# A change to a kernel

A Trainium2 kernel in raw Bass. Each change is traced through the code before it is run; then its result is given, and at the end why.

## The inputs

From the reference program:

~~~python
kernel_name = 'mk_prb_d2_jaxref_r8_92b0a2'
~~~

The reference program's inputs, by name, type and shape:

~~~text
L0_attn_x: float32 [1, 2048, 128]
L0_attn_norm_weight: float32 [128]
L0_attn_Wk: float32 [64, 128]
L0_attn_Wv: float32 [128, 128]
L0_attn_Wq: float32 [64, 128]
L0_attn_eta: float32 [64]
L0_attn_Wout: float32 [128, 128]
L0_ffn_w_gate: float32 [128, 16]
L0_ffn_w_noise: float32 [128, 16]
L0_ffn_W1: float32 [16, 128, 256]
L0_ffn_b1: float32 [16, 256]
L0_ffn_W2: float32 [16, 256, 128]
L0_ffn_b2: float32 [16, 128]
L1_attn_wq: float32 [1, 128, 128]
L1_attn_wk: float32 [1, 128, 128]
L1_attn_wv: float32 [1, 128, 128]
L1_attn_wo: float32 [128, 128]
L1_ffn_w1_w: float32 [512, 128]
L1_ffn_w1_s: float32 [512]
L1_ffn_w2_w: float32 [512, 128]
L1_ffn_w2_s: float32 [512]
L1_ffn_h1_w: float32 [512, 512]
L1_ffn_h1_s: float32 [512]
L1_ffn_h2_w: float32 [512, 512]
L1_ffn_h2_s: float32 [512]
L1_ffn_w3_w: float32 [128, 512]
L1_ffn_w3_s: float32 [128]
~~~

## The kernel

This version passes the check below. Parts that the changes do not touch are left out, as marked.

~~~python
from contextlib import ExitStack
import numpy as np
import concourse.bass as bass
from concourse import mybir
ALU = mybir.AluOpType
ACT = mybir.ActivationFunctionType
# ... lines 7 to 12 stand in the diff
F = 64
HALF = 16
S = T // HALF
L = 2 * HALF
W = S - 1
SH = S // 2 + 1
N = float(F * D)
BANK = 512
EPS_LN, EPS_RMS, ETA_MIN = 1e-5, 1e-6, 1e-6
# ... lines 22 to 31 stand in the diff
R_Z = R_R + (R_R - R_D)
R_END = R_Z + 1
SCAN = R_X - R_N + 1
def shape_constants():
    c = np.zeros((P, C_END), np.float32)
# ... lines 37 to 39 left out
    c[:, C_ONES:C_ONES + P] = 1.0
    return c
class Order:
    def __init__(self, engine, semaphore):
        self.engine, self.semaphore, self.n, self.offset = engine, semaphore, 0, 0
    def did(self, instruction):
        instruction.then_inc(self.semaphore, 1)
        self.n += 1
        return self.n
    def need(self, n):
        self.engine.wait_ge(self.semaphore, n + self.offset)
def program(nc, a, out):
    with ExitStack() as ctx:
        def sb(name, shape, dt=F32):
            return ctx.enter_context(nc.sbuf_tensor(name, shape, dt))
        def sem(name):
            return ctx.enter_context(nc.semaphore(name))
        x = sb("x", [P, NT, D])
        xn = sb("xn", [P, NT, D])
        xT = sb("xT", [P, T])
        con = sb("con", [P, C_END])
        ident = con[:, C_ID:C_ID + P]
        ones = con[:, C_ONES:C_ONES + P]
        wkT = sb("wkT", [P, F])
        wvT = sb("wvT", [P, D])
        wqT = sb("wqT", [P, F])
        woutT = sb("woutT", [P, D])
        normw = sb("normw", [P, 1])
        etac = sb("etac", [P, 1])
        w1e = sb("w1e", [P, EH])
        w2e = sb("w2e", [P, 2, D])
        b1e = sb("b1e", [P, 2])
        b2e = sb("b2e", [P, D])
        st = sb("st", [P, NT, 6])
        mv = sb("mv", [P, NT, 2])
# ... lines 75 to 80 stand in the diff
            at[0] += n
            return arena[:, at[0] - n:at[0]]
        wturn, wswap, wskip, wvT2, wo, WVO, s3 = (take(P) for _ in range(7))
        w1T, w2T, w3T = (take(HID) for _ in range(3))
        w3T = w3T.rearrange("p (m e) -> p m e", m=HT4)
        s1, s2, sh1, sh2, s1h, s12 = (take(HT4) for _ in range(6))
        a_tab = at[0]
        HT = take(2 * T).rearrange("p (h t) -> p h t", h=2)
        cosT, sinT = arena[:, a_tab:a_tab + T], arena[:, a_tab + T:a_tab + 2 * T]
        a_blocks = at[0]
# ... lines 91 to 93 left out
        VT = take(T + HALF)
# ... lines 95 to 124 left out
        a_oj = at[0]
# ... lines 126 to 131 left out
        KF = OJf[0:F, 0:T]
        MS, MQ, DIAG = OJf[0:F, 2 * T:2 * T + D], OJf[0:F, 2 * T + D:2 * T + 2 * D], OJf[:, 2 * T + 2 * D:2 * T + 3 * D]
        MT = OJf[:, 2 * T + 3 * D:2 * T + 3 * D + F]
        g_ = OJf[:, 2 * T + 4 * D:2 * T + 4 * D + 16]
        vt, dv_, d2, sp_ = (g_[:, i:i + 1] for i in range(4))
        kt, su, rs, r2, mean, var, sd, rinv_ = (g_[0:F, i:i + 1] for i in range(4, 12))
        b_at = [a_blocks]
# ... lines 139 to 157 stand in the diff
            sem(n) for n in ("dve_order", "dve_order2", "act_order", "pool_order", "loop_order"))
        var_ready, sd_ready = sem("var_ready"), sem("sd_ready")
        xr_ready, xn_ready, set_once = sem("xr_ready"), sem("xn_ready"), sem("set_once")
        xrt_done, xrt_act, xrt_dve = sem("xrt_done"), sem("xrt_act"), sem("xrt_dve")
        k_done, v_done, kphi_act, vt_ready, vx_ready = sem("k_done"), sem("v_done"), sem("kphi_act"), sem("vt_ready"), sem("vx_ready")
        eta_set, k_ready, ku_ready, ku_act = sem("eta_set"), sem("k_ready"), sem("ku_ready"), sem("ku_act")
        vgram_done, vgram_act, gram_done, gram_act, gram_dve, lanes_done, lanes_act = (
            sem(n) for n in ("vgram_done", "vgram_act", "gram_done", "gram_act", "gram_dve", "lanes_done", "lanes_act"))
        xnt_done, xnt_act, eh_done, eh_act, eo_done, eo_act = (sem(n) for n in ("xnt_done", "xnt_act", "eh_done", "eh_act", "eo_done", "eo_act"))
        q_done, qphi_act, q_ready, xres_ready = sem("q_done"), sem("qphi_act"), sem("q_ready"), sem("xres_ready")
        last_done, last_act, mrow_ready, neg_done, neg_act = (sem(n) for n in ("last_done", "last_act", "mrow_ready", "neg_done", "neg_act"))
        vc_ready, oj_ready, b_ready, sb_ready, rows_set, outer_ready = (
            sem(n) for n in ("vc_ready", "oj_ready", "b_ready", "sb_ready", "rows_set", "outer_ready"))
        ssq_ready, sigma_ready, w_ready, h_ready = sem("ssq_ready"), sem("sigma_ready"), sem("w_ready"), sem("h_ready")
        wts_ready, wcol_done, uw_ready, mw_done, mw_act = (sem(n) for n in ("wts_ready", "wcol_done", "uw_ready", "mw_done", "mw_act"))
        c0_ready, shift_done, agree_ready, count_done, flag_set = (sem(n) for n in ("c0_ready", "shift_done", "agree_ready", "count_done", "flag_set"))
        ao_done, x1_ready = sem("ao_done"), sem("x1_ready")
        token_ready, state_ready, pred_done, d2_ready, ss_done, s_ready = (
            sem(n) for n in ("token_ready", "state_ready", "pred_done", "d2_ready", "ss_done", "s_ready"))
# ... lines 177 to 183 stand in the diff
            sem(n) for n in ("wvo_done", "wvo_act", "turn_done", "skip_done", "skip_act", "rope_dve", "turned_dve", "turned_pool"))
        v1_done, v1_act = sem("v1_done"), sem("v1_act")
        s_done, bias_ready, p_ready, pt_done, pt_act, pt_dve, pv_done, pv_read = (
            sem(n) for n in ("s_done", "bias_ready", "p_ready", "pt_done", "pt_act", "pt_dve", "pv_done", "pv_read"))
        z_done, tanh_ready, hA_ready = sem("z_done"), sem("tanh_ready"), sem("hA_ready")
# ... lines 189 to 194 stand in the diff
        def groups_of(t):
            before = sum((u + 4) // 4 for u in range(t))
            return [(before + k, c, min(4, t + 1 - c)) for k, c in enumerate(range(0, t + 1, 4))]
        NU = HT4 * T // ZC
        counts = [3] * 8 + [2] * 4 + [0] * 5
        GATE_TILE = [list(range(sum(counts[:t]), sum(counts[:t + 1]))) for t in range(NT + 1)]
        GATE_BANK = [(6, 3, 2)[k] for n in counts for k in range(n)]
        GATE_AFTER = [max([w for w in range(u) if GATE_BANK[w] == GATE_BANK[u]], default=None) for u in range(NU)]
        assert len(GATE_BANK) == NU
        V_RUNS = [(b, s0, min(26, S - s0)) for b, s0 in zip((7, 2, 3, 5, 6), range(0, S, 26))]
        KU_RUNS = [(b, c0, min(15, SH - c0)) for b, c0 in zip((4, 7, 0, 1, 2), range(0, SH, 15))]
        K2 = BANK // HALF
        BLOCKS = [(slice(0, HALF), slice(0, L)), (slice(HALF, L), slice(HALF, L))]
# ... lines 208 to 210 left out
        out_dram = out.rearrange("b (n p) d -> p (b n) d", p=P)
        @block.sync
        def _(sp):
            for c in range(4):
                sp.dma_start(x[:, 4 * c:4 * c + 4, :], x_dram[:, 4 * c:4 * c + 4, :]).then_inc(x_in[c], 16)
            sp.dma_start(normw[:], a["L0_attn_norm_weight"].rearrange("(d o) -> d o", o=1)).then_inc(early_in, 16)
            sp.dma_start(etac[0:F, :], a["L0_attn_eta"].rearrange("(d o) -> d o", o=1)).then_inc(eta_in, 16)
            sp.dma_start(etac[F:P, :], a["L0_attn_eta"].rearrange("(d o) -> d o", o=1)).then_inc(eta_in, 16)
            sp.dma_start(w1e[:], a["L0_ffn_W1"][EXPERT]).then_inc(moe_in, 16)
            sp.dma_start(w2e[:], a["L0_ffn_W2"][EXPERT].rearrange("(k p) o -> p k o", p=P)).then_inc(moe_in, 16)
            sp.dma_start(b1e[:], a["b1_by_partition"][EXPERT]).then_inc(moe_in, 16)
            sp.dma_start(b2e[:], a["L0_ffn_b2"][EXPERT:EXPERT + 1, :].broadcast_to([P, D])).then_inc(moe_in, 16)
            sp.dma_start(wqT[:], a["WqT"]).then_inc(late_in, 16)
            sp.dma_start(woutT[:], a["WoutT"]).then_inc(late_in, 16)
            for dst, n in ((wturn, "w_turn"), (wswap, "w_swap"), (wskip, "w_skip"), (wvT2, "wv_T"), (wo, "L1_attn_wo"), (w1T, "w1_T"), (w2T, "w2_T"),
                           (w3T, "w3_T"), (s1, "s1"), (s2, "s2"), (sh1, "sh1"), (sh2, "sh2")):
                sp.dma_start(dst, a[n]).then_inc(small_in, 16)
            sp.dma_start(s3, a["L1_ffn_w3_s"].rearrange("(o d) -> o d", o=1).broadcast_to([P, D])).then_inc(small_in, 16)
# ... lines 229 to 245 stand in the diff
            mm, tr = nc.tensor.matmul, nc.tensor.transpose
            pe.wait_ge(early_in, 16 * 4)
            for n in range(NT):
                pe.wait_ge(xr_ready, n + 1)
                i = tr(PS[:, n // 4, (n % 4) * P:(n % 4 + 1) * P], XR[:, n, :], ident)
# ... lines 251 to 254 left out
            for b, c in enumerate(range(0, SH * HALF, BANK)):
                n = min(BANK, SH * HALF - c)
                for hf in range(2):
                    t0 = hf * (T - SH * HALF)
# ... lines 259 to 263 left out
            for ch in range(4):
                mm(bank(ch), wvT[:, :], xrT[:, ch * BANK:(ch + 1) * BANK], start=True, stop=True).then_inc(v_done, 1)
            pe.wait_ge(late_in, 32)
            pe.wait_ge(vt_ready, 2)
            for hf in range(2):
                for b in range(2):
                    ch = 2 * hf + b
# ... lines 271 to 273 left out
            def values_gram(r):
                b, s0, cnt = V_RUNS[r]
                pe.wait_ge(vt_ready, min((s0 + cnt) * HALF // BANK, 3) + 1)
                pe.wait_ge(vx_ready, (s0 + cnt - 1) * HALF // BANK + 1)
# ... lines 278 to 351 left out
            mm(PS[0:1, 4, 1:2], agree[0:W - 1, :], con[0:W - 1, C_ONES:C_ONES + 1], start=True, stop=True).then_inc(count_done, 1)
            def general():
                with pe.Fori(0, T) as t:
# ... lines 355 to 357 left out
                    mm(PS[:, 1, 0:D], ones, DIAG, start=True, stop=True).then_inc(pred_done, 1)
                    pe.wait_ge(d2_ready, t + 1)
                    mm(PS[:, 2, 0:1], ones, d2, start=True, stop=True).then_inc(ss_done, 1)
                    pe.wait_ge(rows_ready, t + 1)
                    mm(PS[:, 3, 0:1], ones[0:F, :], rs, start=True, stop=True).then_inc(sum_done, 1)
                    pe.wait_ge(sq_rows_ready, t + 1)
                    mm(PS[:, 3, 1:2], ones[0:F, :], r2, start=True, stop=True).then_inc(sq_done, 1)
                pe.wait_ge(state_ready, T + 1)
                tr(PS[:, 0, 0:F], MS, con[0:F, C_ID:C_ID + F]).then_inc(gmt_done, 1)
                pe.wait_ge(gmt_act, 1)
                mm(PS[0:F, 7, 0:D], MT, woutT[:, :], start=True, stop=True).then_inc(gmw_done, 1)
# ... lines 369 to 378 left out
            def normed(c):
# ... lines 380 to 382 left out
                if c >= 2:
                    pe.wait_ge(xt2_act, c - 1)
# ... lines 385 to 387 left out
            def projected(c):
                b = 4 * (c % 2)
                xc = xT[:, c * BANK:(c + 1) * BANK]
                pe.wait_ge(xt2_act, c + 1)
# ... lines 392 to 394 left out
                mm(bank(b + 2), wturn, xc, start=True, stop=True).then_inc(turn_done, 1)
                mm(bank(b + 3), wswap, xc, start=True, stop=True).then_inc(turn_done, 1)
                mm(bank(b + 1), wskip, xc, start=True, stop=True).then_inc(skip_done, 1)
            def values(c):
                b = (0, 4, 1, 5)[c]
                pe.wait_ge(*((xt2_act, c + 3) if c < 2 else (skip_act, 2 * c + 2)))
                for n in range(4 * c, 4 * c + 4):
                    i = mm(PS[:, b, (n % 4) * P:(n % 4 + 1) * P], xT[:, n * P:(n + 1) * P], WVO, start=True, stop=True)
                i.then_inc(v1_done, 1)
            pe.wait_ge(x1_ready, 4)
# ... lines 405 to 409 left out
                if c < 2:
                    normed(c + 2)
            for c in range(4):
                values(c)
            def gated(u):
# ... lines 415 to 422 stand in the diff
                    pe.wait_ge(skip_act, t // 2 + 2)
                    pe.wait_ge(turned_dve, t // 4 + 1)
                    pe.wait_ge(turned_pool, t // 4 + 1)
                    pe.wait_ge(v1_act, t // 4 + 1)
                before = groups_of(t - 1) if t else []
                for k, (gi, c, cnt) in enumerate(groups_of(t)):
                    if k == len(before) and k:
                        pe.wait_ge(hA_ready, max([u for u in range(NU) if GATE_BANK[u] == k], default=-1) + 1)
# ... lines 431 to 433 left out
                    i = mm(PS[:, k, 0:cnt * P], qT1[:, t * P:(t + 1) * P], kT1[:, c * P:(c + cnt) * P], start=True, stop=not last)
                    if last:
                        i = mm(PS[:, k, (cnt - 1) * P:cnt * P], ident, con[:, C_CAUSAL:C_CAUSAL + P], start=False, stop=True)
# ... lines 437 to 444 left out
            def weighted(t, gi, c, cnt):
# ... lines 446 to 449 left out
                if c == 0 and t:
                    pe.wait_ge(pv_read, t)
# ... lines 452 to 455 left out
            for t in range(NT + 1):
# ... lines 457 to 461 left out
                if t < NT:
# ... lines 463 to 466 left out
                for u in GATE_TILE[t][0:1]:
                    gated(u)
                for k, g in enumerate(groups):
                    weighted(t - 1, *g)
                    if k + 2 < len(groups):
# ... lines 472 to 502 stand in the diff
            o = Order(act, act_order)
            act.dma_start(con[:], a["shape_constants"]).then_inc(early_in, 16)
            act.dma_start(wkT[:], a["WkT"]).then_inc(early_in, 16)
            act.dma_start(wvT[:], a["WvT"]).then_inc(early_in, 16)
# ... lines 507 to 510 left out
            for b in range(2):
                act.wait_ge(xrt_done, b + 1)
                f(xrT[:, b * BANK:(b + 1) * BANK], bank(b), ACT.Copy, scale=normw[:, 0:1]).then_inc(xrt_act, 1)
            for h, (c0, c1) in enumerate(((0, BANK), (BANK, SH * HALF))):
# ... lines 515 to 517 left out
                f(KE[:, c0:c1], KE[:, c0:c1], ACT.Exp, scale=-1.0).then_inc(kphi_act, 1)
# ... lines 519 to 523 left out
            for h, (c0, c1, d0) in enumerate(((0, K2, 0), (K2, SH, K2 - 1))):
# ... lines 525 to 527 left out
                f(KU[:, c0:c1, 1, 0:HALF], KU[:, c0:c1, 0, 0:HALF], ACT.Copy, scale=etac[:, 0:1]).then_inc(ku_act, 1)
                f(KU[:, d0:c1 - 1, 1, HALF:L], KU[:, d0 + 1:c1, 0, 0:HALF], ACT.Copy, scale=etac[:, 0:1]).then_inc(ku_act, 1)
            f(QE, QE, ACT.Exp, scale=-1.0).then_inc(qphi_act, 1)
# ... lines 531 to 552 left out
            for b, (r0, cnt, behind) in enumerate(LANE_RUNS):
                act.wait_ge(lanes_done, b + 1)
                src = PS[0:W, b, 0:cnt * 3 * L].rearrange("p (j q t) -> p q j t", q=3, t=L)
# ... lines 556 to 561 left out
            for ch in range(4):
                act.wait_ge(xnt_done, ch + 1)
                f(xT[:, ch * BANK:(ch + 1) * BANK], bank(ch), ACT.Copy).then_inc(xnt_act, 1)
# ... lines 565 to 578 left out
            for j in range(L):
                if 20 <= j < 24:
                    ch = j - 20
# ... lines 582 to 593 left out
            def general():
# ... lines 595 to 602 left out
                for h0 in (0, F):
                    f(MW[h0:h0 + F, :], PS[0:F, 7, 0:D], ACT.Copy).then_inc(gmw_act, 1)
# ... lines 605 to 607 left out
            def normed(c):
                for n in range(4 * c, 4 * c + 2):
                    f(xn[:, n, :], x[:, n, :], ACT.Identity, scale=lnt[:, 1, n:n + 1], bias=lnt[:, 6, n:n + 1]).then_inc(xn2_act, 1)
            act.wait_ge(shift_ready, 1)
            def transposed(c):
                act.wait_ge(xt2_done, c + 1)
                f(xT[:, c * BANK:(c + 1) * BANK], bank(4 * (c % 2)), ACT.Copy).then_inc(xt2_act, 1)
# ... lines 615 to 617 left out
            for c in range(4):
# ... lines 619 to 623 left out
                cols = slice(c * BANK, (c + 1) * BANK)
                act.wait_ge(skip_done, c + 1)
                f(qT1[0:ROT, cols], PS[0:ROT, b + 1, :], ACT.Copy).then_inc(skip_act, 1)
                f(kT1[0:ROT, cols], PS[ROT:P, b + 1, :], ACT.Copy).then_inc(skip_act, 1)
            for c in range(4):
                act.wait_ge(v1_done, c + 1)
                f(V1[:, 4 * c:4 * c + 4, :].rearrange("p n d -> p (n d)"), bank((0, 4, 1, 5)[c]), ACT.Copy).then_inc(v1_act, 1)
            def tanh(u):
# ... lines 632 to 634 left out
                if u >= 3:
                    act.wait_ge(hA_ready, u - 2)
                f(TH[u % 3], PS[:, GATE_BANK[u], 0:ZC], ACT.Tanh, scale=s1h[:, u % HT4:u % HT4 + 1]).then_inc(tanh_ready, 1)
# ... lines 638 to 643 left out
            for t in range(NT + 1):
                copies = turned_back(t - 1) if t else iter(())
                next(copies, None)
                if t < NT:
# ... lines 648 to 650 left out
                    for k, (gi, c, cnt) in enumerate(groups_of(t)):
                        if k == 2:
                            next(copies, None)
                        f(Pr[t % 2][:, c * P:(c + cnt) * P], PS[:, k, 0:cnt * P], ACT.Exp,
                          scale=1.0 / D, bias=nbs[:, t:t + 1], accum_out=rsums[:, gi:gi + 1]).then_inc(p_ready, 1)
                for _ in copies:
# ... lines 657 to 668 stand in the diff
            o = Order(pool, pool_order)
            nc.gpsimd.memset(VX[:, :, HALF:HALF + 1], 1.0).then_inc(set_once, 1)
            nc.gpsimd.memset(VT[:, T:T + HALF], 0.0).then_inc(set_once, 1)
            nc.gpsimd.memset(KU[:, SH - 1, :, HALF:L], 0.0).then_inc(set_once, 1)
            nc.gpsimd.memset(SG, 0.0).then_inc(set_once, 1)
# ... lines 674 to 683 left out
            for ch in range(4):
                pool.wait_ge(vt_ready, ch + 1)
                nc.gpsimd.tensor_copy(VX[:, 32 * ch:32 * ch + 32, 0:HALF], VT[:, ch * BANK:(ch + 1) * BANK].rearrange("p (s i) -> p s i", i=HALF)).then_inc(vx_ready, 1)
            pool.wait_ge(qphi_act, 2)
            tt(QT, QT, QE, ALU.add).then_inc(q_ready, 1)
            pool.wait_ge(rows_set, 3)
            for dst, a_, b_ in ((tmpC, M2, KD), (tmpD, MR, FD)):
                for js, ts in BLOCKS:
                    x_, y_ = lane[:, a_, js], lane[:, b_, ts]
                    sh = [W, js.stop - js.start, ts.stop - ts.start]
                    tt(dst[:, js, ts], x_.unsqueeze(2).broadcast_to(sh), y_.unsqueeze(1).broadcast_to(sh), ALU.mult).then_inc(outer_ready, 1)
            pool.wait_ge(vc_ready, 2)
            for j in range(L - 2):
                n = L - 2 - j
                tt(OJ[j], CC[:, 0, j + 1, j + 2:L].unsqueeze(1).broadcast_to([W, n, n]), VC[:, j, j + 1:L - 1].unsqueeze(2).broadcast_to([W, n, n]),
                   ALU.mult).then_inc(oj_ready, 1)
            xf, xnf = x[:, :, :].rearrange("p n d -> p (n d)"), xn[:, :, :].rearrange("p n d -> p (n d)")
            pool.wait_ge(xn_ready, NT)
            n = o.did(tt(xf, xf, xnf, ALU.add))
            pool.wait_ge(eo_act, 4)
            o.need(n)
# ... lines 705 to 714 stand in the diff
            o = Order(dve, dve_order)
            did, need = o.did, o.need
            R = [lane[:, i, :] for i in range(12)]
            def last():
                need(o.n)
            def statistics(h):
# ... lines 721 to 729 left out
                v.tensor_scalar(lnt[:, 1, 8 * h:8 * h + 8], mv[:, 8 * h:8 * h + 8, 1], 1.0 + EPS_RMS, EPS_RMS * EPS_LN, ALU.mult, ALU.add).then_inc(var_ready, 1)
            def rms_normed(h):
# ... lines 732 to 734 left out
                for n in range(8 * h, 8 * h + 8):
                    v.tensor_scalar(XR[:, n, :], x[:, n, :], mv[:, n, 0:1], lnt[:, 1, n:n + 1], ALU.subtract, ALU.mult).then_inc(xr_ready, 1)
# ... lines 737 to 745 left out
            for b in range(2, 4):
                dve.wait_ge(xrt_done, b + 1)
                v.tensor_scalar(xrT[:, b * BANK:(b + 1) * BANK], bank(b), normw[:, 0:1], None, ALU.mult).then_inc(xrt_dve, 1)
# ... lines 749 to 754 left out
            def values(ch):
                dve.wait_ge(v_done, ch + 1)
                v.tensor_copy(VT[:, ch * BANK:(ch + 1) * BANK], bank(ch)).then_inc(vt_ready, 1)
            def keys(h):
# ... lines 759 to 761 left out
                v.scalar_tensor_tensor(out=KU[:, c0:c1, 0, 0:HALF], in0=z, scalar=0.0, in1=KE[:, c0 * HALF:c1 * HALF].rearrange("p (c i) -> p c i", i=HALF),
                                       op0=ALU.max, op1=ALU.add).then_inc(k_ready, 1)
# ... lines 764 to 774 left out
            for n in range(NT):
                v.tensor_scalar(xn[:, n, :], x[:, n, :], mv[:, n, 0:1], lnt[:, 0, n:n + 1], ALU.subtract, ALU.mult).then_inc(xn_ready, 1)
# ... lines 777 to 916 left out
            def general():
# ... lines 918 to 924 left out
                with dve.Fori(0, T) as t:
# ... lines 926 to 940 left out
                    v.tensor_reduce(rs, MS, AX.X, ALU.add).then_inc(rows_ready, 1)
# ... lines 942 to 946 left out
                    v.tensor_tensor_reduce(out=MQ, in0=MS, in1=MS, scale=1.0, scalar=0.0, op0=ALU.mult, op1=ALU.add, accum_out=r2).then_inc(sq_rows_ready, 1)
                    dve.wait_ge(sq_done, t + 1)
                    v.tensor_scalar(var, PS[0:F, 3, 1:2], 1.0 / N, EPS_LN, ALU.mult, ALU.add).then_inc(var_s_ready, 1)
# ... lines 950 to 954 left out
                dve.wait_ge(state_ready, T + 1)
            general_path(dve, general)
            o2 = Order(dve, dve_order2)
            did, need = o2.did, o2.need
            dve.wait_ge(xres_ready, 1)
            for b in range(4):
                xb = x[:, 4 * b:4 * b + 4, :].rearrange("p n d -> p (n d)")
                dve.wait_ge(ao_done, b + 1)
                v.tensor_tensor(xb, xb, bank(4 + b), ALU.add).then_inc(x1_ready, 1)
# ... lines 964 to 966 left out
                dve.wait_ge(x1_ready, b + 1)
# ... lines 968 to 973 left out
            v.tensor_scalar(lnt[:, 0, :], mv[:, :, 1], EPS_LN, None, ALU.add).then_inc(var2_ready, 1)
            dve.wait_ge(small_in, 16 * 13)
            v.tensor_scalar(s1h, s1, 0.5, None, ALU.mult).then_inc(scales_ready, 1)
            v.scalar_tensor_tensor(out=s12, in0=s1, scalar=0.5, in1=s2, op0=ALU.mult, op1=ALU.mult).then_inc(scales_ready, 1)
# ... lines 978 to 980 left out
            def normed(c):
                for n in range(4 * c + 2, 4 * c + 4):
                    v.tensor_scalar(xn[:, n, :], x[:, n, :], mv[:, n, 0:1], lnt[:, 1, n:n + 1], ALU.subtract, ALU.mult).then_inc(xn2_dve, 1)
            normed(0)
            normed(1)
            dve.wait_ge(tab_in, 32)
            for c in range(4):
                b = 4 * (c % 2)
                cols = slice(c * BANK, (c + 1) * BANK)
                if c >= 2:
                    dve.wait_ge(turned_pool, c - 1)
                    dve.wait_ge(turned_dve, c - 1)
                dve.wait_ge(turn_done, 2 * c + 1)
                v.tensor_tensor(TURN[c % 2][:, 0, :], bank(b + 2), cosT[:, cols], ALU.mult).then_inc(rope_dve, 1)
                dve.wait_ge(turn_done, 2 * c + 2)
                v.tensor_tensor(TURN[c % 2][:, 1, :], bank(b + 3), sinT[:, cols], ALU.mult).then_inc(rope_dve, 1)
                if c < 2:
                    normed(c + 2)
                dve.wait_ge(rope_dve, 2 * c + 2)
                v.tensor_tensor(qT1[ROT:P, cols], TURN[c % 2][0:ROT, 0, :], TURN[c % 2][0:ROT, 1, :], ALU.add).then_inc(turned_dve, 1)
            def gate(u):
                m, c = u % HT4, u // HT4
# ... lines 1003 to 1011 stand in the diff
                        dve.wait_ge(pt_done, gi + 1)
                        v.tensor_copy(PT[t % 2][:, c * P:(c + cnt) * P], PS[:, 5, 0:cnt * P]).then_inc(pt_dve, 1)
                        yield
            for t in range(NT + 1):
                if t < NT:
                    groups = groups_of(t)
                    for k, (gi, c, cnt) in enumerate(groups):
                        dve.wait_ge(s_done, gi + 1)
                        i = did(v.tensor_reduce(mxb[:, gi:gi + 1], PS[:, k, 0:cnt * P], AX.X, ALU.max))
                    need(i)
                    g0, g1 = groups[0][0], groups[-1][0]
                    top = mxb[:, g0:g1 + 1]
                    if g1 > g0:
                        need(did(v.tensor_reduce(mxs[:, t:t + 1], top, AX.X, ALU.max)))
                        top = mxs[:, t:t + 1]
                    v.tensor_scalar(nbs[:, t:t + 1], top, -1.0 / D, None, ALU.mult).then_inc(bias_ready, 1)
                copies = turned_back(t - 1) if t else iter(())
                for _ in copies:
# ... lines 1030 to 1035 stand in the diff
                    total = rsums[:, g0:g0 + 1]
                    if g1 > g0:
                        total = rsum[:, t - 1:t]
                        need(did(v.tensor_reduce(total, rsums[:, g0:g1 + 1], AX.X, ALU.add)))
                    need(did(v.reciprocal(rinv[:, t - 1:t], total)))
                    dve.wait_ge(pv_done, t)
                    v.scalar_tensor_tensor(out=x[:, t - 1, :], in0=PS[:, 7, ((t - 1) % 4) * D:((t - 1) % 4 + 1) * D], scalar=rinv[:, t - 1:t],
# ... lines 1043 to 1056 stand in the diff
def rotary_tables():
    freqs = np.power(np.float32(10000.0), -np.arange(ROT // 2, dtype=np.float32) / np.float32(ROT // 2))
    angle = (np.arange(T, dtype=np.float32)[None, :] * freqs[:, None]).astype(np.float32)
    cos, sin = np.cos(angle).astype(np.float32), np.sin(angle).astype(np.float32)
    return np.concatenate([cos] * 4), np.concatenate([-sin, sin] * 2)
def kernel(**inputs):
# ... lines 1063 to 1067 left out
    arrays.update({n: given[m].T for n, m in TRANSPOSED.items()})
    arrays.update({n: given[m].reshape(-1, P).T for n, m in BY_PARTITION.items()})
# ... lines 1070 to 1073 left out
    for n, cols in (("w_turn", dims[:ROT]), ("w_swap", np.roll(dims[:ROT], ROT // 2)), ("w_skip", dims[ROT:])):
# ... lines 1075 to 1083 left out
~~~

## The check

Each version is built for the chip and then run in the instruction-level simulator with its race detector on. The run must end, and the outputs must be finite and agree with the reference within bounds. A version can fail by a data race, a semaphore race, a deadlock, NaN or inf, wrong values, a read of memory that it has not written, or a refusal by the build. The simulator fills memory that was never written with NaN and refuses most reads of bytes that still belong to an earlier tile.

## Change 1, to the kernel above

~~~diff
--- before.py
+++ after.py
@@ -7,6 +7,7 @@
 AX = mybir.AxisListType
 F32 = mybir.dt.float32
 I32 = mybir.dt.int32
+F16 = mybir.dt.float16
 P = 128
 T, D = 2048, 128
 NT = T // P
@@ -22,10 +23,12 @@
 EXPERT = 1
 EH = 256
 HID = 512
-TOLERANCE = 2.0 ** -8
+TOLERANCE = 2.0 ** -12
 HT4 = HID // P
 ROT = 64
 ZC = 256
+LOW = 2.0 ** 11
+LIMIT = 2.0 ** 15
 C_ID, C_CAUSAL, C_ONES, C_END = 0, 128, 256, 384
 RW = L + 2
 R_N, R_0, R_CD, R_D, R_G, R_T, R_Q, R_B, R_R, R_E, R_X = range(L, L + 11)
@@ -75,6 +78,7 @@
         lnt = sb("lnt", [P, 7, NT])
         mxb = sb("mxb", [P, 40])
         rsums = sb("rsums", [P, 40])
+        small = sb("small", [P, 40])
         arena = sb("arena", [P, 45000])
         at = [0]
         def take(n):
@@ -139,19 +143,35 @@
         def second(n):
             b_at[0] += n
             return arena[:, b_at[0] - n:b_at[0]]
-        h1T, h2T = (second(HT4 * HID).rearrange("p (k o) -> p k o", k=HT4) for i in range(2))
+        w1H, w1L, w2H, w2L = (second(HID // 2).bitcast(F16) for _ in range(4))
+        w3H, w3L = (second(HID // 2).bitcast(F16).rearrange("p (m e) -> p m e", m=HT4) for _ in range(2))
+        h1H, h1L, h2H, h2L = (second(HT4 * HID // 2).bitcast(F16).rearrange("p (k o) -> p k o", k=HT4) for _ in range(4))
+        xH, xL = (second(T // 2).bitcast(F16) for _ in range(2))
         qT1, kT1 = second(T), second(T)
         V1 = second(T).rearrange("p (n e) -> p n e", n=NT)
-        hA, hB = (second(HT4 * T).rearrange("p (m t) -> p m t", m=HT4) for _ in range(2))
+        hAf, hBf = second(HT4 * T), second(HT4 * T)
+        (hAH, hAL), (hBH, hBL) = ((h[:, i * HT4 * T // 2:(i + 1) * HT4 * T // 2].bitcast(F16).rearrange("p (m t) -> p m t", m=HT4) for i in range(2))
+                                  for h in (hAf, hBf))
         Pr = [second(T) for _ in range(2)]
         PT = [second(T), xn[:, :, :].rearrange("p n d -> p (n d)")]
-        assert b_at[0] <= at[0] <= 45000, (b_at, at)
-        TH = [hB[:, 3, ZC * i:ZC * (i + 1)] for i in range(3)]
-        ZG = hB[:, 3, 3 * ZC:4 * ZC]
-        TURN = [hB[:, c, 0:2 * BANK].rearrange("p (k t) -> p k t", k=2) for c in range(2)]
+        assert max(b_at[0], at[0]) <= 45000, (b_at, at)
+        TURN = [hBf[:, T * c:T * c + 2 * BANK].rearrange("p (k t) -> p k t", k=2) for c in range(2)]
+        xd = hBf[:, T + 2 * BANK:T + 3 * BANK]
+        h1S, h2S = (hBf[:, c:c + HT4 * HID].rearrange("p (k o) -> p k o", k=HT4) for c in (2 * T, 0))
+        WC = [hBf[:, T + HID * i:T + HID * (i + 1)] for i in range(2)]
+        gate_ = [hBf[:, 3 * T + ZC * i:3 * T + ZC * (i + 1)] for i in range(8)]
+        TH, ZA, ZG, zd = gate_[0:3], gate_[3:6], gate_[6], gate_[7]
+        FP, RP = ([q[:, BANK * i:BANK * (i + 1)] for i in range(4)] for q in (qT1, kT1))
+        fin, ysc = V1, Pr[0]
+        h1G, h2G = (q.rearrange("p (k o) -> p k o", k=HT4) for q in (qT1, kT1))
+        gA, gB, gC, gz = (hAf[:, T * i:T * (i + 1)].rearrange("p (m t) -> p m t", m=HT4) for i in range(4))
+        gT = hBf[:, 0:T].rearrange("p (m t) -> p m t", m=HT4)
+        s12a, tern, ends = small[:, 0:HT4], small[:, 4:15], small[:, 16:16 + 3 * HT4]
+        sums, reach, tmax, top_, ends_ok, fits = small[:, 28:30], small[:, 30:32], small[:, 32:33], small[:, 33:34], small[:, 34:35], small[:, 35:36]
         mxs, nbs, rsum, rinv = (lnt[:, i, :] for i in range(2, 6))
         PS = ctx.enter_context(nc.psum_tensor("PS", [P, 8, BANK], F32))
         flag = sb("flag", [1, 1], I32)
+        fits_flag = sb("fits_flag", [1, 1], I32)
         x_in = [sem(f"x_in{c}") for c in range(4)]
         early_in, eta_in, moe_in, late_in = sem("early_in"), sem("eta_in"), sem("moe_in"), sem("late_in")
         dve_order, dve_order2, act_order, pool_order, loop_order = (
@@ -177,7 +197,7 @@
         rows_ready, sum_done, sq_rows_ready, sq_done, var_s_ready, sd_s_ready = (
             sem(n) for n in ("rows_ready", "sum_done", "sq_rows_ready", "sq_done", "var_s_ready", "sd_s_ready"))
         gmt_done, gmt_act, gmw_done, gmw_act = (sem(n) for n in ("gmt_done", "gmt_act", "gmw_done", "gmw_act"))
-        tab_in, small_in, h_in = sem("tab_in"), sem("small_in"), sem("h_in")
+        tab_in, small_in, h_in = sem("tab_in"), sem("small_in"), [sem(f"h_in{i}") for i in range(2)]
         var2_ready, sd2_ready, shift_ready, xn2_act, xn2_dve, xt2_done, xt2_act = (
             sem(n) for n in ("var2_ready", "sd2_ready", "shift_ready", "xn2_act", "xn2_dve", "xt2_done", "xt2_act"))
         wvo_done, wvo_act, turn_done, skip_done, skip_act, rope_dve, turned_dve, turned_pool = (
@@ -189,6 +209,11 @@
         g1_done, g1_act, g2_done, g2_act, y_done, out_ready = (
             sem(n) for n in ("g1_done", "g1_act", "g2_done", "g2_act", "y_done", "out_ready"))
         scales_ready = sem("scales_ready")
+        w16_ready, xl_ready, gate_low, wc_ready, tern_ready, rest_ready, low_ready, pool2_order = (
+            sem(n) for n in ("w16_ready", "xl_ready", "gate_low", "wc_ready", "tern_ready", "rest_ready", "low_ready", "pool2_order"))
+        sums_ready, sums_done, fits_ready, fits_done, fits_set = (sem(n) for n in ("sums_ready", "sums_done", "fits_ready", "fits_done", "fits_set"))
+        gw_in, gz_done, gt_ready, ga_ready, gh_done, gb_ready, gy_done, gy_read, net_order = (
+            sem(n) for n in ("gw_in", "gz_done", "gt_ready", "ga_ready", "gh_done", "gb_ready", "gy_done", "gy_read", "net_order"))
         out_sem = sem("out_sem")
         def bank(b, rows=P, cols=BANK):
             return PS[0:rows, b, 0:cols]
@@ -229,17 +254,24 @@
             sp.wait_ge(eo_done, 4)
             for i, n in enumerate(("cos", "sin")):
                 sp.dma_start((cosT, sinT)[i], a[n]).then_inc(tab_in, 16)
-            sp.wait_ge(x1_ready, 1)
-            for dst, n in ((h1T, "h1_T"), (h2T, "h2_T")):
-                sp.dma_start(dst, a[n]).then_inc(h_in, 16)
+            sp.wait_ge(x1_ready, 4)
+            sp.dma_start(h1S, a["h1_T"]).then_inc(h_in[0], 16)
+            sp.wait_ge(turned_dve, 4)
+            sp.wait_ge(turned_pool, 4)
+            sp.dma_start(h2S, a["h2_T"]).then_inc(h_in[1], 16)
             for c in range(4):
                 sp.wait_ge(out_ready, c + 1)
-                sp.dma_start(out_dram[:, 4 * c:4 * c + 4, :], x[:, 4 * c:4 * c + 4, :]).then_inc(out_sem, 16)
+                sp.dma_start(out_dram[:, 4 * c:4 * c + 4, :], fin[:, 4 * c:4 * c + 4, :]).then_inc(out_sem, 16)
             sp.wait_ge(out_sem, 64)
         def general_path(engine, run):
             engine.wait_ge(flag_set, 1)
             agreed = engine.value_load(flag[0:1, 0:1], min_val=0, max_val=1)
             with engine.If(agreed == 0):
+                run()
+        def network_general_path(engine, run):
+            engine.wait_ge(fits_set, 1)
+            fit = engine.value_load(fits_flag[0:1, 0:1], min_val=0, max_val=1)
+            with engine.If(fit == 0):
                 run()
         @block.tensor
         def _(pe):
@@ -415,8 +447,14 @@
                 m, c = u % HT4, u // HT4
                 if GATE_AFTER[u] is not None:
                     pe.wait_ge(hA_ready, GATE_AFTER[u] + 1)
-                for k, w in enumerate((w1T, w2T)):
-                    i = mm(PS[:, GATE_BANK[u], k * ZC:(k + 1) * ZC], w[:, m * P:(m + 1) * P], xT[:, c * ZC:(c + 1) * ZC], start=True, stop=True)
+                if u == 0:
+                    pe.wait_ge(w16_ready, 4)
+                if u % (2 * HT4) == 0:
+                    pe.wait_ge(xl_ready, u // (2 * HT4) + 1)
+                for k, (wH, wL) in enumerate(((w1H, w1L), (w2H, w2L))):
+                    z = PS[:, GATE_BANK[u], k * ZC:(k + 1) * ZC]
+                    mm(z, wH[:, m * P:(m + 1) * P], xH[:, c * ZC:(c + 1) * ZC], start=True, stop=False)
+                    i = mm(z, wL[:, m * P:(m + 1) * P], xL[:, c * ZC:(c + 1) * ZC], start=False, stop=True)
                 i.then_inc(z_done, 1)
             def scores(t):
                 if t % 4 == 0:
@@ -472,31 +510,62 @@
                         turn_round(t - 1, *groups[k + 2])
                 for u in GATE_TILE[t][1:]:
                     gated(u)
-            pe.wait_ge(h_in, 32)
-            pe.wait_ge(hA_ready, 32)
+                if t == NT - 2:
+                    pe.wait_ge(sums_ready, 2)
+                    mm(PS[:, 6, 0:2], ones, sums, start=True, stop=True).then_inc(sums_done, 1)
+            pe.wait_ge(fits_ready, 1)
+            mm(PS[0:1, 6, 2:3], fits, con[:, C_ONES:C_ONES + 1], start=True, stop=True).then_inc(fits_done, 1)
+            pe.wait_ge(w16_ready, 4 + 22)
+            pe.wait_ge(gate_low, NU)
             pe.wait_ge(pv_read, NT)
-            for layer, (w, src, done, read) in enumerate(((h1T, hA, g1_done, g1_act), (h2T, hB, g2_done, g2_act))):
+            for layer, (wH, wL, sH, sL, done, read) in enumerate(((h1H, h1L, hAH, hAL, g1_done, g1_act), (h2H, h2L, hBH, hBL, g2_done, g2_act))):
                 for ch in range(4):
+                    cols = slice(ch * BANK, (ch + 1) * BANK)
                     if layer:
-                        pe.wait_ge(g1_act, 4 * ch + 4)
+                        pe.wait_ge(low_ready, 4 * ch + 4)
                     for m in range(HT4):
                         u = 4 * ch + m
                         if u >= 8:
                             pe.wait_ge(read, u - 7)
                         elif layer:
                             pe.wait_ge(g1_act, 8 + u + 1)
+                        elif u == 6:
+                            pe.wait_ge(fits_set, 1)
                         for k in range(HT4):
-                            i = mm(bank(u % 8), w[:, k, m * P:(m + 1) * P], src[:, k, ch * BANK:(ch + 1) * BANK], start=(k == 0), stop=(k == HT4 - 1))
+                            mm(bank(u % 8), wH[:, k, m * P:(m + 1) * P], sH[:, k, cols], start=(k == 0), stop=False)
+                            i = mm(bank(u % 8), wL[:, k, m * P:(m + 1) * P], sL[:, k, cols], start=False, stop=(k == HT4 - 1))
                         i.then_inc(done, 1)
             for n in range(NT):
                 if n % 4 == 0:
-                    pe.wait_ge(g2_act, n + 4)
+                    pe.wait_ge(low_ready, 16 + n + 4)
                     if n == 0:
                         pe.wait_ge(g2_act, 12)
+                y = PS[:, n // 4, (n % 4) * P:(n % 4 + 1) * P]
                 for k in range(HT4):
-                    i = mm(PS[:, n // 4, (n % 4) * P:(n % 4 + 1) * P], hA[:, k, n * P:(n + 1) * P], w3T[:, k, :], start=(k == 0), stop=(k == HT4 - 1))
+                    mm(y, hAH[:, k, n * P:(n + 1) * P], w3H[:, k, :], start=(k == 0), stop=False)
+                    i = mm(y, hAL[:, k, n * P:(n + 1) * P], w3L[:, k, :], start=False, stop=(k == HT4 - 1))
                 if n % 4 == 3:
                     i.then_inc(y_done, 1)
+            def network():
+                pe.wait_ge(gw_in, 32)
+                with pe.Fori(0, 4) as c:
+                    xc = xT[:, bass.ds(c * BANK, BANK)]
+                    for m in range(HT4):
+                        mm(bank(m), w1T[:, m * P:(m + 1) * P], xc, start=True, stop=True)
+                        mm(bank(4 + m), w2T[:, m * P:(m + 1) * P], xc, start=True, stop=True).then_inc(gz_done, 1)
+                    for b0, w, src in ((0, h1G, gA), (4, h2G, gB)):
+                        (pe.wait_ge(ga_ready, c * HT4 + HT4) if b0 == 0 else pe.wait_ge(gb_ready, c * 2 * HT4 + HT4))
+                        for m in range(HT4):
+                            for k in range(HT4):
+                                i = mm(bank(b0 + m), w[:, k, m * P:(m + 1) * P], src[:, k, :], start=(k == 0), stop=(k == HT4 - 1))
+                            i.then_inc(gh_done, 1)
+                    pe.wait_ge(gb_ready, c * 2 * HT4 + 2 * HT4)
+                    for n in range(4):
+                        for k in range(HT4):
+                            i = mm(PS[:, 0, n * P:(n + 1) * P], gC[:, k, n * P:(n + 1) * P], w3T[:, k, :], start=(k == 0), stop=(k == HT4 - 1))
+                    i.then_inc(gy_done, 1)
+                    pe.wait_ge(gy_read, c + 1)
+            network_general_path(pe, network)
         @block.scalar
         def _(act):
             f = nc.scalar.activation
@@ -657,12 +726,23 @@
                     pass
                 for u in GATE_TILE[t]:
                     tanh(u)
-            for dst, s_, done, read in ((hB, sh1, g1_done, g1_act), (hA, sh2, g2_done, g2_act)):
-                for ch in range(4):
+            for layer, (s_, done, read) in enumerate(((sh1, g1_done, g1_act), (sh2, g2_done, g2_act))):
+                for u in range(4 * HT4):
+                    piece = 4 * HT4 * layer + u
+                    act.wait_ge(done, u + 1)
+                    if piece >= 4:
+                        act.wait_ge(rest_ready, piece - 3)
+                    f(FP[u % 4], bank(u % 8), ACT.Gelu, scale=s_[:, u % HT4:u % HT4 + 1]).then_inc(read, 1)
+            def network():
+                with act.Fori(0, 4) as c:
                     for m in range(HT4):
-                        u = 4 * ch + m
-                        act.wait_ge(done, u + 1)
-                        f(dst[:, m, ch * BANK:(ch + 1) * BANK], bank(u % 8), ACT.Gelu, scale=s_[:, m:m + 1]).then_inc(read, 1)
+                        act.wait_ge(gz_done, c * HT4 + m + 1)
+                        f(gT[:, m, :], bank(m), ACT.Tanh, scale=s1h[:, m:m + 1]).then_inc(gt_ready, 1)
+                    for i, (b0, dst, s_) in enumerate(((0, gB, sh1), (4, gC, sh2))):
+                        for m in range(HT4):
+                            act.wait_ge(gh_done, c * 2 * HT4 + i * HT4 + m + 1)
+                            f(dst[:, m, :], bank(b0 + m), ACT.Gelu, scale=s_[:, m:m + 1]).then_inc(gb_ready, 1)
+            network_general_path(act, network)
         @block.gpsimd
         def _(pool):
             tt = nc.gpsimd.tensor_tensor
@@ -705,10 +785,69 @@
             n = o.did(tt(xf, xf, MOE, ALU.add))
             o.need(n)
             tt(x[:, :, :], x[:, :, :], b2e[:, :].unsqueeze(1).broadcast_to([P, NT, D]), ALU.add).then_inc(xres_ready, 1)
+            o2 = Order(pool, pool2_order)
+            def parts(high, low, value, rest, order):
+                order.need(order.did(nc.gpsimd.tensor_copy(high, value)))
+                order.need(order.did(tt(rest, value, high, ALU.subtract)))
+                return nc.gpsimd.tensor_scalar(low, rest, LOW, None, ALU.mult)
+            def halves(high, low, w):
+                nc.gpsimd.tensor_copy(high, w).then_inc(w16_ready, 1)
+                nc.gpsimd.tensor_scalar(low, w, 1.0 / LOW, None, ALU.mult).then_inc(w16_ready, 1)
+            pool.wait_ge(small_in, 16 * 13)
+            pool.wait_ge(x1_ready, 4)
+            halves(w1H, w1L, w1T)
+            halves(w2H, w2L, w2T)
             for c in range(4):
                 cols = slice(c * BANK, (c + 1) * BANK)
                 pool.wait_ge(rope_dve, 2 * c + 2)
+                (pool.wait_ge(xl_ready, c) if c else pool.wait_ge(w16_ready, 4))
                 tt(kT1[ROT:P, cols], TURN[c % 2][ROT:P, 0, :], TURN[c % 2][ROT:P, 1, :], ALU.add).then_inc(turned_pool, 1)
+                pool.wait_ge(xt2_act, c + 1)
+                pool.wait_ge(turned_pool, c + 1)
+                parts(xH[:, cols], xL[:, cols], xT[:, cols], xd, o2).then_inc(xl_ready, 1)
+            def gate_parts(u):
+                m, c = u % HT4, u // HT4
+                cols = slice(c * ZC, (c + 1) * ZC)
+                pool.wait_ge(hA_ready, u + 1)
+                if u:
+                    pool.wait_ge(gate_low, u)
+                parts(hAH[:, m, cols], hAL[:, m, cols], ZA[u % 3], zd, o2).then_inc(gate_low, 1)
+            def weights(i):
+                if i in (3, 7):
+                    pool.wait_ge(h_in[(i - 3) // 4], 16)
+                k = (i - 3) % 4
+                w = (w1T, w2T, w3T.rearrange("p m e -> p (m e)"))[i] if i < 3 else (h1S, h2S)[(i - 3) // 4][:, k, :]
+                if i == 2:
+                    halves(w3H.rearrange("p m e -> p (m e)"), w3L.rearrange("p m e -> p (m e)"), w)
+                elif i > 2:
+                    halves((h1H, h2H)[(i - 3) // 4][:, k, :], (h1L, h2L)[(i - 3) // 4][:, k, :], w)
+                if i == 0:
+                    pool.wait_ge(turned_dve, 4)
+                    pool.wait_ge(turned_pool, 4)
+                    pool.wait_ge(xl_ready, 4)
+                if i >= 2:
+                    pool.wait_ge(tern_ready, i - 1)
+                wc = WC[i % 2]
+                o2.need(o2.did(tt(wc, w, w, ALU.mult)))
+                o2.need(o2.did(nc.gpsimd.tensor_scalar(wc, wc, -1.0, None, ALU.add)))
+                tt(wc, wc, w, ALU.mult).then_inc(wc_ready, 1)
+            for u in range(NU):
+                gate_parts(u)
+                if u % 2 == 1 and u // 2 < 11:
+                    weights(u // 2)
+            for piece in range(2 * 4 * HT4):
+                ch, m = piece // HT4 % 4, piece % HT4
+                pool.wait_ge(rest_ready, piece + 1)
+                nc.gpsimd.tensor_scalar((hBL, hAL)[piece // (4 * HT4)][:, m, ch * BANK:(ch + 1) * BANK], RP[m], LOW, None, ALU.mult).then_inc(low_ready, 1)
+            def network():
+                pool.wait_ge(y_done, 4)
+                pool.dma_start(h1G, a["h1_T"]).then_inc(gw_in, 16)
+                pool.dma_start(h2G, a["h2_T"]).then_inc(gw_in, 16)
+                pool.wait_ge(gy_read, 4)
+                pool.wait_ge(out_sem, 64)
+                pool.dma_start(out_dram, fin).then_inc(out_sem, 16)
+                pool.wait_ge(out_sem, 80)
+            network_general_path(pool, network)
         @block.vector
         def _(dve):
             v = nc.vector
@@ -1003,9 +1142,15 @@
                 dve.wait_ge(tanh_ready, u + 1)
                 if u:
                     dve.wait_ge(hA_ready, u)
+                if u >= 3:
+                    dve.wait_ge(gate_low, u - 2)
                 need(did(v.scalar_tensor_tensor(out=ZG, in0=TH[u % 3], scalar=1.0, in1=PS[:, GATE_BANK[u], 0:ZC], op0=ALU.add, op1=ALU.mult)))
-                v.scalar_tensor_tensor(out=hA[:, m, c * ZC:(c + 1) * ZC], in0=PS[:, GATE_BANK[u], ZC:2 * ZC], scalar=s12[:, m:m + 1], in1=ZG,
+                v.scalar_tensor_tensor(out=ZA[u % 3], in0=PS[:, GATE_BANK[u], ZC:2 * ZC], scalar=s12[:, m:m + 1], in1=ZG,
                                        op0=ALU.mult, op1=ALU.mult).then_inc(hA_ready, 1)
+                i = (u - 5) // 2
+                if u % 2 == 1 and 0 <= i < 11:
+                    dve.wait_ge(wc_ready, i + 1)
+                    v.tensor_reduce(tern[:, i:i + 1], WC[i % 2], AX.X, ALU.max, apply_absolute_value=True).then_inc(tern_ready, 1)
             def turned_back(t):
                 for gi, c, cnt in groups_of(t):
                     if gi % 2 == 1:
@@ -1030,6 +1175,24 @@
                     pass
                 for u in GATE_TILE[t][0:1]:
                     gate(u)
+                if t == NT - 3:
+                    need(did(v.tensor_tensor(s12a, s1, s2, ALU.mult)))
+                    v.tensor_reduce(sums[:, 0:1], s12a, AX.X, ALU.add, apply_absolute_value=True).then_inc(sums_ready, 1)
+                    v.tensor_reduce(sums[:, 1:2], sh1, AX.X, ALU.add, apply_absolute_value=True).then_inc(sums_ready, 1)
+                if t == NT - 1:
+                    dve.wait_ge(sums_done, 1)
+                    need(did(v.tensor_scalar(reach[:, 0:1], PS[:, 6, 0:1], float(D * D), None, ALU.mult)))
+                    i = did(v.tensor_tensor(reach[:, 1:2], reach[:, 0:1], PS[:, 6, 1:2], ALU.mult))
+                    did(v.tensor_scalar(ends[:, 0:HT4], s12a, float(D * D), None, ALU.mult))
+                    did(v.tensor_scalar(ends[:, HT4:2 * HT4], sh1, reach[:, 0:1], None, ALU.mult))
+                    need(i)
+                    did(v.tensor_scalar(ends[:, 2 * HT4:3 * HT4], sh2, reach[:, 1:2], None, ALU.mult))
+                    dve.wait_ge(tern_ready, 11)
+                    i = did(v.tensor_reduce(tmax, tern, AX.X, ALU.max))
+                    need(i)
+                    need(did(v.tensor_reduce(top_, ends, AX.X, ALU.max, apply_absolute_value=True)))
+                    need(did(v.tensor_scalar(ends_ok, top_, LIMIT, None, ALU.is_le)))
+                    v.scalar_tensor_tensor(out=fits, in0=tmax, scalar=0.0, in1=ends_ok, op0=ALU.is_le, op1=ALU.mult).then_inc(fits_ready, 1)
                 if t:
                     g0, g1 = groups_of(t - 1)[0][0], groups_of(t - 1)[-1][0]
                     dve.wait_ge(p_ready, g1 + 1)
@@ -1043,14 +1206,39 @@
                                            in1=x[:, t - 1, :], op0=ALU.mult, op1=ALU.add).then_inc(pv_read, 1)
                 for u in GATE_TILE[t][1:]:
                     gate(u)
+            dve.wait_ge(fits_done, 1)
+            v.tensor_scalar(fits_flag[:, :], PS[0:1, 6, 2:3], P - 0.5, None, ALU.is_ge).then_inc(fits_set, 1)
+            for piece in range(2 * 4 * HT4):
+                ch, m = piece // HT4 % 4, piece % HT4
+                high = (hBH, hAH)[piece // (4 * HT4)][:, m, ch * BANK:(ch + 1) * BANK]
+                dve.wait_ge((g1_act, g2_act)[piece // (4 * HT4)], piece % (4 * HT4) + 1)
+                need(did(v.tensor_copy(high, FP[m])))
+                if piece >= 4:
+                    dve.wait_ge(low_ready, piece - 3)
+                v.tensor_tensor(RP[m], FP[m], high, ALU.subtract).then_inc(rest_ready, 1)
             for b in range(4):
                 dve.wait_ge(y_done, b + 1)
-                dve.wait_ge(pv_read, NT)
-                w = hB[:, 0, b * BANK:(b + 1) * BANK]
+                w = ysc[:, b * BANK:(b + 1) * BANK]
                 need(did(v.tensor_tensor(w.rearrange("p (n e) -> p n e", n=4), bank(b).rearrange("p (n e) -> p n e", n=4),
                                          s3.unsqueeze(1).broadcast_to([P, 4, D]), ALU.mult)))
                 xb = x[:, 4 * b:4 * b + 4, :].rearrange("p n d -> p (n d)")
-                v.tensor_tensor(xb, xb, w, ALU.add).then_inc(out_ready, 1)
+                v.tensor_tensor(fin[:, 4 * b:4 * b + 4, :].rearrange("p n d -> p (n d)"), xb, w, ALU.add).then_inc(out_ready, 1)
+            def network():
+                xf, ff = x[:, :, :].rearrange("p n d -> p (n d)"), fin[:, :, :].rearrange("p n d -> p (n d)")
+                dve.wait_ge(out_sem, 64)
+                with dve.Fori(0, 4) as c:
+                    for m in range(HT4):
+                        dve.wait_ge(gt_ready, c * HT4 + m + 1)
+                        v.scalar_tensor_tensor(out=gz[:, m, :], in0=gT[:, m, :], scalar=1.0, in1=bank(m), op0=ALU.add, op1=ALU.mult).then_inc(net_order, 1)
+                        dve.wait_ge(net_order, c * (HT4 + 1) + m + 1)
+                        v.scalar_tensor_tensor(out=gA[:, m, :], in0=bank(4 + m), scalar=s12[:, m:m + 1], in1=gz[:, m, :],
+                                               op0=ALU.mult, op1=ALU.mult).then_inc(ga_ready, 1)
+                    dve.wait_ge(gy_done, c + 1)
+                    v.tensor_tensor(ysc[:, 0:BANK].rearrange("p (n e) -> p n e", n=4), bank(0).rearrange("p (n e) -> p n e", n=4),
+                                    s3.unsqueeze(1).broadcast_to([P, 4, D]), ALU.mult).then_inc(net_order, 1)
+                    dve.wait_ge(net_order, c * (HT4 + 1) + HT4 + 1)
+                    v.tensor_tensor(ff[:, bass.ds(c * BANK, BANK)], xf[:, bass.ds(c * BANK, BANK)], ysc[:, 0:BANK], ALU.add).then_inc(gy_read, 1)
+            network_general_path(dve, network)
 INPUTS = ["L0_attn_x", "L0_attn_norm_weight", "L0_attn_eta", "L0_ffn_W1", "L0_ffn_W2", "L0_ffn_b2", "L1_attn_wo", "L1_ffn_w3_s"]
 TRANSPOSED = {"WkT": "L0_attn_Wk", "WvT": "L0_attn_Wv", "WqT": "L0_attn_Wq", "WoutT": "L0_attn_Wout", "w1_T": "L1_ffn_w1_w", "w2_T": "L1_ffn_w2_w"}
 BY_PARTITION = {"s1": "L1_ffn_w1_s", "s2": "L1_ffn_w2_s", "sh1": "L1_ffn_h1_s", "sh2": "L1_ffn_h2_s"}
~~~

### Trace

1. Hunks in order.
- F16 is added. TOLERANCE becomes 2^-12. LOW and LIMIT are new.
- `small` [P,40] is added.
- The second arena layout has fp16 high/low weights and activations. `hBf` is shared by TURN, xd, h1S, h2S, WC and eight gate buffers. FP and RP lie on qT1 and kT1, `fin` on V1, `ysc` on Pr[0].
- `h_in` becomes two semaphores, and new semaphores and `fits_flag` appear.
- SP: h1 and h2 load into hBf, and output comes from `fin`.
- `network_general_path` is added.
- PE: split matmuls in the gates, two small matmuls in bank 6, split layers, `network`.
- ACT: Gelu goes to FP.
- Pool: halves, parts, ternary test, low parts.
- DVE: ZA, tern, fits chain, high/rest, `fin`.

2. Layout of hBf, 8192 fp32 columns with T = 2048. TURN[0] is 0:1024, TURN[1] 2048:3072, xd 3072:3584, h1S 4096:6144, h2S 0:2048, WC 2048:3072, gates 6144:8192. hBH covers 0:4096 and hBL 4096:8192. h2S lies on TURN[0], and SP waits `turned_dve` 4 and `turned_pool` 4 before that load. WC lies on TURN[1], and `weights(0)` waits for both at 4. Those overlaps are ordered. The arena's earlier tenants are in left-out lines; the printed SP and Pool code waits `x1_ready` 4.

3. Gate schedule. NU = 4·2048/256 = 32, and counts are 24 + 8 = 32, so gates end at t = 11. Banks rotate 6, 3, 2 and then 6, 3. Can DVE, Pool and ACT block each other here? DVE gate(5) waits `wc_ready` 1, produced by Pool `weights(0)` after gate_parts(1), which needs `hA_ready` 2. Pool `weights(2)`, after gate_parts(5), waits `tern_ready` 1 from DVE gate(5), whose hA increment and reduction do not depend on `weights(2)`. Middle trip: gate(9) waits `gate_low` 7, from gate_parts(6), which follows `weights(2)`; that is already released. Last: gate(25) waits `wc_ready` 11 from `weights(10)` at Pool u = 21, which needs `tern_ready` 9 from gate(21), which needs `wc_ready` 9 from `weights(8)` at Pool u = 17. No cycle.

4. Gate buffer reuse. ZA[u % 3] is rewritten after `gate_low` u-2, that is, after Pool finished u-3. zd is reused after `gate_low` u. TH[u % 3] is guarded by `hA_ready` u-2. The Trainium skill's GPSIMD page warns that consecutive Pool instructions are no barrier between cores; `parts` puts `order.need` between its dependent steps, and the WC chain does likewise.

5. Bank 6 for the sums. `mm(PS[:, 6, 0:2], ones, sums...)` runs at the end of PE trip 14. The last bank-6 gate is u = 30. At t = 12 score group k = 3 opens bank 3, whose last gate is u = 31, so PE already waited `hA_ready` 32. Bank 6 is free. The matmul needs `sums_ready` 2 from DVE trip 13. DVE trip 15 waits `sums_done` after turned_back(14), whose `pt_done` comes from PE trip 15. No cycle.

6. The fits chain on DVE. `need(i)` for reach[:,1:2] follows two later `did` operations, all incremented by DVE itself in queue order. `need(i)` after tmax counts every earlier increment, so `ends` is complete before `top_`. Each tensor_tensor has only one PSUM input. `fits_ready` follows `tern_ready` 11. This is satisfiable, so PE passes `pe.wait_ge(fits_ready, 1)` and issues the [1,1] matmul.

7. The next PE line is `pe.wait_ge(w16_ready, 4 + 22)`, a target of 26. Which instructions increment `w16_ready`? The semaphore is created in this diff, and only `halves` carries it: one increment on the high `tensor_copy`, one on the low `tensor_scalar`, so two a call.
- Before the gates: `halves(w1H, w1L, w1T)` and `halves(w2H, w2L, w2T)` give 4.
- In the loop, `if u % 2 == 1 and u // 2 < 11: weights(u // 2)` calls i = 0 (u = 1) to i = 10 (u = 21), eleven calls.
- i = 0 and i = 1: `if i == 2` and `elif i > 2` are both false, so no halves. They only run the ternary test on w1T and w2T.
- i = 2: one call for w3T, +2, total 6.
- i = 3 to 6: four slices of h1, +8, total 14.
- i = 7 to 10: four slices of h2, +8, total 22.

8. Could a missing four come from elsewhere? The other uses of `w16_ready` are waits: PE at u == 0 for 4, Pool at c == 0 for 4, and this one. Neither Pool's `network` nor the low-part loop increments it. The 22 reads like a grand total, or like 2·11 if all eleven weights calls made halves; two of the eleven do not. The semaphore ends at 22 and the target is 26.

9. What follows the stuck wait. PE never issues layer 0, so `g1_done` stays 0. ACT waits `g1_done` 1. DVE completes the fits flag (its matmul was issued before the stuck wait), sets `fits_set`, and then waits `g1_act` 1. Pool waits `rest_ready` 1. SP waits `out_ready` 1. Nobody can raise `w16_ready` further: Pool's remaining program holds no `halves` call. All five engines stand still.

10. Remaining places, briefly. In layers 0 and 1, FP reuse is guarded by `rest_ready` piece-3 and RP by `low_ready` piece-3. The last layer waits `low_ready` 16+n+4 and `g2_act` 12 for banks 0 to 3. These would be ordered if reached. Numerically, ternary weights and weights / 2^11 are exact in fp16, and lows scaled by 2^11 fit.

11. In `network`, PE starts bank 0 after `gw_in` 32, which Pool's DMAs raise after `y_done` 4, while DVE may still read banks 0 to 3 for `fin`; no `out_ready` wait is seen. That is a possible race, but only if the fits test fails, and it lies behind the stuck wait.

12. Weighing. The shortfall of 22 against 26 holds on every schedule and whatever the flag values, and is reached before any output DMA. The `network` race lies later and is conditional. No earlier fault was found in the printed lines, though the TOLERANCE test's lines are partly left out. The forecast is a hang at PE's `w16_ready` wait before the first hidden layer.

Verdict before the run: it deadlocks (chance of passing: 3 in 100).

### Result

The version failed with a data race.

~~~text
RaceCondition: Single-core race (core 0)
WRITE(arena) without proper synchronization with prior op WRITE(arena) that updates h_in1 to 16, but this WRITE only waited on h_in1 >= 0. The prior op is SDMA packets on HWDGE queue of SP (qSPDynamicHW) engines 0,1,2,3,4,5,6,7,8,9,10,11,12,13,14,15 (#29 on engine 0).
Prior Instruction I-85 :  SP DMACopy wait:S[turned_pool]>=4 out=[dt.float32@arena_set+28568:[[45000, 128], [1, 2048]]] in=[dt.float32@h2_T_set:[[2048, 128], [1, 2048]]] queue=qSPDynamicHW mode=Copy oob_is_err=True cce_op=AluOpType.bypass single_packet=False ant_dge_precooked=True  update:S[h_in1]+=16
Current Instruction I-2628 :  PL TensorCopy wait:S[hA_ready]>=1 out=[dt.float16@arena_set+57136:[[90000, 128], [1, 256]]] in=[dt.float32@arena_set+35480:[[45000, 128], [1, 256]]]  update:S[pool2_order]++1
~~~

## Trying a fix

The current write, Pool's `tensor_copy` in `gate_parts(0)`, starts at fp16 57136, so fp32 28568. Its input `ZA[0]` at 35480 lies 6912 past `hBf`, which puts `hBf` at 28568: the prior write, the `h2S` DMA, starts there too. `hAH` should start 8192 lower. The change's nested generator binds `h` late: unpacking exhausts the outer generator before either inner one runs, so both use `hBf` and `hAH` is `hBH`. Pool has not waited for `h_in[1]`, since the buffers were meant to be disjoint. An inner list evaluates each `h` at once; an added wait would leave the aliasing. No other printed unpacking nests generators. Steps 7 and 11 name two later faults, mended too: the total is 22, and `network` needs `out_ready` 4.

~~~diff
--- before.py
+++ after.py
@@ -151,5 +151,5 @@
         V1 = second(T).rearrange("p (n e) -> p n e", n=NT)
         hAf, hBf = second(HT4 * T), second(HT4 * T)
-        (hAH, hAL), (hBH, hBL) = ((h[:, i * HT4 * T // 2:(i + 1) * HT4 * T // 2].bitcast(F16).rearrange("p (m t) -> p m t", m=HT4) for i in range(2))
+        (hAH, hAL), (hBH, hBL) = ([h[:, i * HT4 * T // 2:(i + 1) * HT4 * T // 2].bitcast(F16).rearrange("p (m t) -> p m t", m=HT4) for i in range(2)]
                                   for h in (hAf, hBf))
         Pr = [second(T) for _ in range(2)]
@@ -516,5 +516,5 @@
             pe.wait_ge(fits_ready, 1)
             mm(PS[0:1, 6, 2:3], fits, con[:, C_ONES:C_ONES + 1], start=True, stop=True).then_inc(fits_done, 1)
-            pe.wait_ge(w16_ready, 4 + 22)
+            pe.wait_ge(w16_ready, 4 + 18)
             pe.wait_ge(gate_low, NU)
             pe.wait_ge(pv_read, NT)
@@ -549,4 +549,5 @@
             def network():
                 pe.wait_ge(gw_in, 32)
+                pe.wait_ge(out_ready, 4)
                 with pe.Fori(0, 4) as c:
                     xc = xT[:, bass.ds(c * BANK, BANK)]
~~~

`hAH` and `hAL` now fill `hAf`, apart from `h2S`, `WC` and the gate buffers, with no new space. PE's target 22 is the number of increments Pool makes, and they depend on nothing behind that wait. DVE raises `out_ready` to 4 before its own `network`, so the added wait closes no cycle. The remaining risk is a further fault in the fp16 layers or in a rarely taken path, and the left-out lines of the first arena layout. Chance of passing: 74 in 100.

The patched version passed the check.

The run confirms that the aliasing and the excess target are gone from the patched version, which was not run on a chip. The patch cures the fault: the list gives each view its own storage and adds no order. The result does not show that `network` was entered, so `pe.wait_ge(out_ready, 4)` rests on the code.

## Why change 1 failed

The deciding rule is Python's own: the element expression of a lazy inner generator looks up an outer variable when the generator is advanced, not when it is made. Before the change, `hA` and `hB` came from one flat generator with a `second` call each, so they could not share columns.

The second fault's rule is that a wait passes only if the increments in the program reach its target.

A chip would meet the fault too, since Pool's write does not wait for the `h2S` load: the Trainium skill's DMA page gives the completion semaphore as the order a kernel has. Even with that order, the A parts would overwrite `h1S`, `h2S` and gate buffers.

The trace in hindsight. Step 2 left the gap. It states "hBH covers 0:4096 and hBL 4096:8192" and checks the tenants of `hBf`, but never works out where `hAH` and `hAL` lie. Stepping through `for h in (hAf, hBf)` with its lazy inner generator would have shown all four in `hBf`.

Step 4 inherits this. It clears the gate buffers, yet `hAL` at m = 2 starts at 4096 + 2 · 1024 = 6144 of `hBf`, which is `TH[0]`. Step 10 inherits it as well: "These would be ordered if reached" overlooks that, in layer 0, PE would read `hAH` for the later m while DVE writes `hBH` over the same columns with no wait between them.

Steps 7 and 8 counted correctly. That second fault was real but masked by the race, and the patched version lowers the target to `4 + 18`. Step 12 ranked it first because the aliasing was missed; `gate_parts(0)` comes earlier.

Step 11 was right that the printed `network` lines of the failing version have no `out_ready` wait. The patched version adds one; whether the race bites without it was not run.

To carry over. When a change carves buffers with nested generator expressions, step through the unpacking to see which value each lazy inner expression reads, and compute every view's start before judging overlaps.
